# Reordered start-up of the conditioning phase and of each FFN pair: load, rounding, low-part and matmul order across four engine programs, with new start conditions for the conditioning units

A Trainium2 kernel in raw Bass, reviewed for correctness before it was run.

## The reference

~~~python
import numpy as np
import jax
import jax.numpy as jnp
def _softmax(x, axis=-1):
    return jax.nn.softmax(x, axis=axis)
def _gelu(x):
    return jax.nn.gelu(x, approximate=True)
def _silu(x):
    return jax.nn.silu(x)
def _sigmoid(x):
    return jax.nn.sigmoid(x)
def _layernorm(x, axis=-1, eps=1e-05):
    m = jnp.mean(x, axis=axis, keepdims=True)
    v = jnp.var(x, axis=axis, keepdims=True)
    return (x - m) / jnp.sqrt(v + eps)
def _scatter_add(tgt, idx, src, axis=0):
    return tgt.at[idx].add(src)
def _segment_sum(src, seg, n):
    return jax.ops.segment_sum(src, seg, n)
kernel_name = 'mk_adaln_ffn_d1_seqx_r4_b45fbd'
def setup_inputs(seed: int=0):
    np.random.seed(seed)
    _w = jnp.asarray
    def _rec_inputs():
        import jax
        import jax.numpy as jnp
        _rk = jax.random.key(seed)
        x = -0.000125 + 0.9999 * jax.random.normal(jax.random.fold_in(_rk, 1), (8, 256, 1024), jnp.float32)
        _lenS = 256 - jax.random.randint(jax.random.fold_in(_rk, 7), (8,), 0, max(1, 256 // 4) + 1, jnp.int32)
        _lenS2 = 256 - jax.random.randint(jax.random.fold_in(_rk, 8), (8,), 0, max(1, 256 // 4) + 1, jnp.int32)
        itok_B_0_23 = jax.random.randint(jax.random.fold_in(_rk, 11), (8,), 0, 24, jnp.int32)
        return (x, itok_B_0_23)
    x, itok_B_0_23 = _rec_inputs()
    def _L0_cond_setup():
        import jax, jax.numpy as jnp
        import numpy as np
        R = 16
        ALPHA = 32
        SCALING = ALPHA / R
        SLOTS = 32
        IN_F = 1024
        OUT_F = 1024
        B, T = (8, 256)
        key = jax.random.key(seed)
        k1, k2, k3, k4, k5, k6 = jax.random.split(key, 6)
        x = jax.random.normal(k1, (B, T, IN_F), dtype=jnp.float32)
        adapter_mapping = jax.random.randint(k2, (B,), 0, SLOTS, dtype=jnp.int32)
        W = jax.random.normal(k3, (OUT_F, IN_F), dtype=jnp.float32) * 0.02
        b = jax.random.normal(k4, (OUT_F,), dtype=jnp.float32) * 0.02
        lora_As = jax.random.normal(k5, (SLOTS, IN_F, R), dtype=jnp.float32) * 0.02
        lora_Bs = jax.random.normal(k6, (SLOTS, R, OUT_F), dtype=jnp.float32) * 0.02
        return {'x': x, 'adapter_mapping': adapter_mapping, 'W': W, 'b': b, 'lora_As': lora_As, 'lora_Bs': lora_Bs}
    _L0_cond_all = _L0_cond_setup()
    _L0_cond_in = {k: v for k, v in _L0_cond_all.items() if k in ('W', 'b', 'lora_As', 'lora_Bs')}
    del _L0_cond_all
    def _L0_ffn_setup():
        import jax, jax.numpy as jnp
        import numpy as np
        GROUP = 64
        def dequantize(W_q, scale, zero):
            out, half = W_q.shape
            hi = W_q >> 4 & 15
            lo = W_q & 15
            w = jnp.stack([hi, lo], axis=-1).reshape(out, half * 2).astype(scale.dtype)
            w = w.reshape(out, -1, GROUP)
            w = (w - zero[:, :, None]) * scale[:, :, None]
            return w.reshape(out, half * 2)
        key = jax.random.key(seed)
        ks = jax.random.split(key, 10)
        hidden, inter = (1024, 2752)
        B, S = (4, 256)
        x = jax.random.normal(ks[0], (B, S, hidden), dtype=jnp.float32)
        gate_Wq = jax.random.randint(ks[1], (inter, hidden // 2), 0, 64, dtype=jnp.int32)
        up_Wq = jax.random.randint(ks[2], (inter, hidden // 2), 0, 64, dtype=jnp.int32)
        down_Wq = jax.random.randint(ks[3], (hidden, inter // 2), 0, 64, dtype=jnp.int32)
        gate_scale = jax.random.uniform(ks[4], (inter, hidden // GROUP)) * 0.01 + 0.0001
        gate_zero = jax.random.uniform(ks[5], (inter, hidden // GROUP)) * 15.0
        up_scale = jax.random.uniform(ks[6], (inter, hidden // GROUP)) * 0.01 + 0.0001
        up_zero = jax.random.uniform(ks[7], (inter, hidden // GROUP)) * 15.0
        down_scale = jax.random.uniform(ks[8], (hidden, inter // GROUP)) * 0.01 + 0.0001
        down_zero = jax.random.uniform(ks[9], (hidden, inter // GROUP)) * 15.0
        return {'x': x, 'gate_Wq': gate_Wq, 'up_Wq': up_Wq, 'down_Wq': down_Wq, 'gate_scale': gate_scale, 'gate_zero': gate_zero, 'up_scale': up_scale, 'up_zero': up_zero, 'down_scale': down_scale, 'down_zero': down_zero}
    _L0_ffn_all = _L0_ffn_setup()
    _L0_ffn_in = {k: v for k, v in _L0_ffn_all.items() if k in ('gate_Wq', 'up_Wq', 'down_Wq', 'gate_scale', 'gate_zero', 'up_scale', 'up_zero', 'down_scale', 'down_zero')}
    del _L0_ffn_all
    return {'x': x, 'itok_B_0_23': itok_B_0_23, 'L0_cond_W': _L0_cond_in['W'], 'L0_cond_b': _L0_cond_in['b'], 'L0_cond_lora_As': _L0_cond_in['lora_As'], 'L0_cond_lora_Bs': _L0_cond_in['lora_Bs'], 'L0_ffn_gate_Wq': _L0_ffn_in['gate_Wq'], 'L0_ffn_up_Wq': _L0_ffn_in['up_Wq'], 'L0_ffn_down_Wq': _L0_ffn_in['down_Wq'], 'L0_ffn_gate_scale': _L0_ffn_in['gate_scale'], 'L0_ffn_gate_zero': _L0_ffn_in['gate_zero'], 'L0_ffn_up_scale': _L0_ffn_in['up_scale'], 'L0_ffn_up_zero': _L0_ffn_in['up_zero'], 'L0_ffn_down_scale': _L0_ffn_in['down_scale'], 'L0_ffn_down_zero': _L0_ffn_in['down_zero']}
def reference(x, itok_B_0_23, L0_cond_W, L0_cond_b, L0_cond_lora_As, L0_cond_lora_Bs, L0_ffn_gate_Wq, L0_ffn_up_Wq, L0_ffn_down_Wq, L0_ffn_gate_scale, L0_ffn_gate_zero, L0_ffn_up_scale, L0_ffn_up_zero, L0_ffn_down_scale, L0_ffn_down_zero):
    import jax
    import jax.numpy as jnp
    def _L0_cond_ref(x, adapter_mapping, W, b, lora_As, lora_Bs):
        import jax, jax.numpy as jnp
        import numpy as np
        R = 16
        ALPHA = 32
        SCALING = ALPHA / R
        SLOTS = 32
        IN_F = 1024
        OUT_F = 1024
        B, T = (8, 256)
        base_out = jnp.einsum('bti,oi->bto', x, W) + b
        A = lora_As[adapter_mapping]
        Bm = lora_Bs[adapter_mapping]
        lora_h = jnp.einsum('bti,bir->btr', x, A)
        lora_out = jnp.einsum('btr,bro->bto', lora_h, Bm)
        return base_out + lora_out * SCALING
    def _L0_ffn_ref(x, gate_Wq, up_Wq, down_Wq, gate_scale, gate_zero, up_scale, up_zero, down_scale, down_zero):
        import jax, jax.numpy as jnp
        import numpy as np
        GROUP = 64
        def dequantize(W_q, scale, zero):
            out, half = W_q.shape
            hi = W_q >> 4 & 15
            lo = W_q & 15
            w = jnp.stack([hi, lo], axis=-1).reshape(out, half * 2).astype(scale.dtype)
            w = w.reshape(out, -1, GROUP)
            w = (w - zero[:, :, None]) * scale[:, :, None]
            return w.reshape(out, half * 2)
        Wg = dequantize(gate_Wq, gate_scale, gate_zero)
        Wu = dequantize(up_Wq, up_scale, up_zero)
        Wd = dequantize(down_Wq, down_scale, down_zero)
        g = jnp.einsum('bsh,ih->bsi', x, Wg)
        u = jnp.einsum('bsh,ih->bsi', x, Wu)
        h = jax.nn.silu(g) * u
        return jnp.einsum('bsi,hi->bsh', h, Wd)
    x = x + _L0_ffn_ref(_L0_cond_ref(x, itok_B_0_23, L0_cond_W, L0_cond_b, L0_cond_lora_As, L0_cond_lora_Bs), L0_ffn_gate_Wq, L0_ffn_up_Wq, L0_ffn_down_Wq, L0_ffn_gate_scale, L0_ffn_gate_zero, L0_ffn_up_scale, L0_ffn_up_zero, L0_ffn_down_scale, L0_ffn_down_zero)
    return x
_drawn_inputs = setup_inputs
def setup_inputs(seed=0):
    import zlib
    import numpy as np
    out = dict(_drawn_inputs(seed))
    spreads = {}
    factors = {'L0_cond_b': 8.0}
    for name, (base, spread) in spreads.items():
        noise = np.random.default_rng([zlib.crc32(name.encode()), seed]).standard_normal(out[name].shape)
        drawn = base * np.exp(spread * noise) if base else spread * noise
        out[name] = jnp.asarray(drawn.astype(out[name].dtype))
    for name, factor in factors.items():
        out[name] = (out[name] * factor).astype(out[name].dtype)
    return out
~~~

## The kernel before

This version passed the check below.

~~~python
from contextlib import ExitStack
import concourse.bass as bass
from concourse import mybir
F32 = mybir.dt.float32
F32R = mybir.dt.float32r
I32 = mybir.dt.int32
ALU = mybir.AluOpType
ACT = mybir.ActivationFunctionType
ds = bass.ds
P = 128
D = 1024
KT = D // P
MB = KT // 2
NT = 512
BT = 256
R = 16
HALVES = 2
TN = 2
HT = TN * NT
INTER = 2752
PAIRS = INTER // (2 * P)
NPAIR = PAIRS + 1
TAIL = INTER - PAIRS * 2 * P
LASTM = TAIL - P
TAILJ = TAIL // 2
GROUPS = 16
LORA_SCALE = 2.0
SLOTS = 32
X_CHUNKS = 4
UNITS = TN * KT
GU = NPAIR * 4
UP = GU - TN
DN = TN * KT
DH = NPAIR * DN
SP_PAIR = 6
STEPS = 4 + PAIRS * SP_PAIR + 2
CR = 4
def build(nc, xT, idx, wT, bias, loraA, loraB, guq, gusz, dq, dsz, out):
    ctx = ExitStack()
    with ctx:
        def sb(name, shape, dt):
            return ctx.enter_context(nc.sbuf_tensor(name, shape, dt))
        def pb(name, shape):
            return ctx.enter_context(nc.psum_tensor(name, shape, F32))
        def sem(name):
            return ctx.enter_context(nc.semaphore(name))
        Ch = sb("Ch", [P, KT, HT], F32R)
        Cl = sb("Cl", [P, KT, HT], F32R)
        acc = sb("acc", [P, KT, HT], F32)
        Wh = sb("Wh", [P, 2, 2 * D], F32R)
        Wl = sb("Wl", [P, 2, 2 * D], F32R)
        Hh = sb("Hh", [P, 2 * TN * HT], F32R)
        Hl = sb("Hl", [P, 2 * TN * HT], F32R)
        raw = sb("raw", [P, 2, D], I32)
        sz = sb("sz", [P, 2, 2, 2, P], F32)
        rawd = sb("rawd", [P, D], I32)
        szd = sb("szd", [P, 2, D], F32)
        tmp = sb("tmp", [P, 2, D], F32)
        sg = sb("sg", [P, 2, NT], F32)
        hf = sb("hf", [P, 2, NT], F32)
        lh = sb("lh", [P, NT], F32R)
        araw = sb("araw", [P, 2, KT * R], F32)
        A = sb("A", [P, 2 * KT, 3 * R], F32R)
        unused = sb("unused", [P, 1], F32)
        bcol = sb("bcol", [P, KT], F32)
        pg = pb("pg", [P, 2, 2, NT])
        pd = pb("pd", [P, 4, NT])
        x_in = [sem(f"x_in{c}") for c in range(X_CHUNKS)]
        w_in = [sem(f"w_in{q}") for q in range(2)]
        gu_in = [sem(f"gu_in{q}") for q in range(2)]
        d_in = sem("d_in")
        a_in = sem("a_in")
        b_in = sem("b_in")
        acc_in = [sem(f"acc_in{n}") for n in range(TN)]
        bias_in = sem("bias_in")
        stored = sem("stored")
        acc_free = sem("acc_free")
        szd_zero = sem("szd_zero")
        lora_zero = sem("lora_zero")
        x_high = sem("x_high")
        a_high = sem("a_high")
        b_high = sem("b_high")
        w_high = sem("w_high")
        lh_high = sem("lh_high")
        c_high = sem("c_high")
        q_high = sem("q_high")
        h_high = sem("h_high")
        sig_done = sem("sig_done")
        set_loaded = sem("set_loaded")
        u_copied = sem("u_copied")
        x_split = sem("x_split")
        a_split = sem("a_split")
        b_split = sem("b_split")
        w_split = sem("w_split")
        lh_split = sem("lh_split")
        c_split = sem("c_split")
        gu_split = sem("gu_split")
        wd_split = sem("wd_split")
        h_split = sem("h_split")
        unpacked = sem("unpacked")
        centered = sem("centered")
        scaled = sem("scaled")
        silu_done = sem("silu_done")
        hf_done = sem("hf_done")
        added = sem("added")
        lora_mm = sem("lora_mm")
        c_mm = sem("c_mm")
        g_mm = sem("g_mm")
        u_mm = sem("u_mm")
        d_mm = sem("d_mm")
        block = ctx.enter_context(nc.Block())
        def f(ap):
            return ap.bitcast(F32)
        x_raw = [tmp[:, 0, :], tmp[:, 1, :], sg[:, :, :].rearrange("p s n -> p (s n)"),
                 hf[:, :, :].rearrange("p s n -> p (s n)")]
        def x_part(n, c):
            if n == 0 and c == 0:
                return Wl[:, 0, D:2 * D], Wl[:, 1, D:2 * D]
            return tuple(t[:, c * 2 * NT:(c + 1) * 2 * NT] for t in (Hh, Hl))
        def gu_part(t, slot, v):
            return t[:, slot, :].rearrange("p (g v n) -> p g v n", g=2, v=2)[:, :, v, :]
        def wd_part(t, tile):
            return t[:, TN * HT + tile * D:TN * HT + (tile + 1) * D]
        def h_part(t, tile, n, p0=0, p1=P):
            return t[p0:p1, tile * HT + n * NT:tile * HT + (n + 1) * NT]
        def step(j, i):
            return 4 + j * SP_PAIR + i
        @block.sync
        def _(sp):
            sp.dma_start(bcol[:, :], bias).then_inc(bias_in, 16)
            def load_gate_up(half, T, slot):
                sp.dma_start(raw[:, slot, :], guq[ds(T, 1), :, :].rearrange("t p n -> (t p) n"))\
                    .then_inc(gu_in[slot], 16)
                sp.dma_start(sz[:, slot, :, :, :].rearrange("p z g n -> p (z g n)"),
                             gusz[ds(T, 1), :, :].rearrange("t g n -> (t g) n").unsqueeze(1)
                             .broadcast_to([GROUPS, P // GROUPS, 4 * P])).then_inc(gu_in[slot], 16)
            def load_down(T):
                sp.dma_start(rawd[:, :], dq[ds(T, 1), :, :].rearrange("t p n -> (t p) n")).then_inc(d_in, 16)
                sp.dma_start(szd[:, :, :].rearrange("p z n -> p (z n)"),
                             dsz[ds(T, 1), :, :].rearrange("t g n -> (t g) n").unsqueeze(1)
                             .broadcast_to([4, P // 4, 2 * D])).then_inc(d_in, 16)
            with sp.Fori(0, HALVES) as half:
                def load_x(n, c):
                    if n > 0:
                        sp.wait_ge(x_split, half * 2 * X_CHUNKS + c + 1)
                    elif c < 2:
                        sp.wait_ge(wd_split, half * 2 * NPAIR + CR)
                    else:
                        sp.wait_ge(h_split, half * GU + CR)
                    sp.dma_start(x_raw[c], xT[ds(half * TN + n, 1), :, c * 2 * NT:(c + 1) * 2 * NT]
                                 .rearrange("t p n -> (t p) n")).then_inc(x_in[c], 16)
                def load_w(n, o):
                    i = n * KT + o
                    if i >= 2:
                        sp.wait_ge(w_split, half * UNITS + i - 1)
                    else:
                        sp.wait_ge(scaled, half * STEPS + CR)
                    sp.dma_start(f(raw[:, o % 2, :]), wT[o, :, :]).then_inc(w_in[o % 2], 16)
                def load_a(n):
                    if n > 0:
                        sp.wait_ge(a_split, half * TN + n)
                    for b in range(2):
                        sp.dma_start(araw[:, b, :], loraA[ds(adapters[n * 2 + b], 1), :, :]
                                     .rearrange("s p n -> (s p) n")).then_inc(a_in, 16)
                def load_b(n):
                    if n > 0:
                        sp.wait_ge(b_split, half * TN + n)
                    else:
                        sp.wait_ge(szd_zero, half + 1)
                    for b in range(2):
                        for r in range(0, P, 32):
                            sp.dma_start(szd[r:r + R, b, :], loraB[ds(adapters[n * 2 + b], 1), :, :]
                                         .rearrange("s p n -> (s p) n")).then_inc(b_in, 16)
                load_x(0, 0)
                adapters = [sp.value_load(idx[0:1, ds(half * TN * 2 + b, 1)], min_val=0, max_val=SLOTS - 1)
                            for b in range(TN * 2)]
                load_a(0)
                load_w(0, 0)
                for c in range(1, X_CHUNKS):
                    load_x(0, c)
                load_b(0)
                for o in range(1, 4):
                    load_w(0, o)
                for c in range(X_CHUNKS):
                    load_x(1, c)
                load_a(1)
                load_b(1)
                for o in range(4, KT):
                    load_w(0, o)
                for o in range(KT):
                    load_w(1, o)
                for t in range(2):
                    sp.wait_ge(w_split, half * UNITS + UNITS - 1 + t)
                    load_gate_up(half, t, t)
                sp.wait_ge(b_split, half * TN + TN)
                load_down(0)
                sp.wait_ge(acc_free, half + 1)
                for n in range(TN):
                    sp.dma_start(acc[:, :, n * NT:(n + 1) * NT],
                                 xT[ds(half * TN + n, 1), :, :].rearrange("t p (k c) -> (t p) k c", k=KT))\
                        .then_inc(acc_in[n], 16)
                with sp.Fori(0, PAIRS) as j:
                    for t in range(2):
                        sp.wait_ge(scaled, half * STEPS + j * SP_PAIR + 2 * t + 2 + CR)
                        load_gate_up(half, j * 2 + 2 + t, t)
                    sp.wait_ge(scaled, half * STEPS + step(j, 2) + CR)
                    load_down(j + 1)
                sp.wait_ge(scaled, half * STEPS + step(PAIRS, 1) + CR)
                load_down(NPAIR)
        @block.gpsimd
        def _(pool):
            pool.memset(f(lh[:, :]), 0.0).then_inc(lora_zero, 1)
            pool.memset(f(A[:, :, :]), 0.0).then_inc(lora_zero, 1)
            pool.sem_inc(acc_free, 1)
            with pool.Fori(0, HALVES) as half:
                for n in range(TN):
                    for q in range(2):
                        pool.wait_ge(added, half * DH + PAIRS * DN + n * KT + (q + 1) * 4 + CR)
                        pool.wait_ge(added, CR)
                        pool.dma_start(out[ds(half * TN + n, 1), :, q * 4 * NT:(q + 1) * 4 * NT]
                                       .rearrange("t p (k c) -> (t p) k c", k=4),
                                       acc[:, q * 4:(q + 1) * 4, n * NT:(n + 1) * NT]).then_inc(stored, 16)
                pool.wait_ge(stored, (half + 1) * 64)
                pool.sem_inc(acc_free, 1)
            pool.wait_ge(stored, HALVES * 64)
        @block.scalar
        def _(act):
            act.wait_ge(lora_zero, 2)
            act.activation(unused[0:1, :], f(lh[0:1, 0:1]), ACT.Sigmoid).then_inc(set_loaded, 1)
            act.wait_ge(set_loaded, 1)
            def round_to(dst, src, done, by=1):
                act.activation(dst, src, ACT.Copy).then_inc(done, by)
            with act.Fori(0, HALVES) as half:
                def round_x(n, c):
                    if n == 0:
                        if c == 0:
                            act.wait_ge(g_mm, half * GU + CR)
                        elif c == 1:
                            act.wait_ge(d_mm, half * DH + CR)
                    elif c == 1:
                        act.wait_ge(c_mm, half * UNITS + KT)
                    act.wait_ge(x_in[c], (half * TN + n + 1) * 16)
                    round_to(x_part(n, c)[0], x_raw[c], x_high)
                def round_w(n, o):
                    i = n * KT + o
                    if i >= 2:
                        act.wait_ge(c_mm, half * UNITS + i - 1)
                    elif i == 0:
                        act.wait_ge(g_mm, half * GU + CR)
                    act.wait_ge(w_in[o % 2], (half * KT + i // 2 + 1) * 16)
                    round_to(Wh[:, o % 2, 0:D], f(raw[:, o % 2, :]), w_high)
                def round_a(n):
                    if n > 0:
                        act.wait_ge(lora_mm, half * TN + n)
                    act.wait_ge(a_in, (half * TN + n + 1) * 32)
                    round_to(A[:, :, 0:R], araw[:, :, :].rearrange("p b (k r) -> p (b k) r", r=R), a_high)
                def round_b(n):
                    act.wait_ge(b_in, (half * TN + n + 1) * 128)
                    for b in range(2):
                        round_to(Wh[:, b, D:2 * D], szd[:, b, :], b_high)
                def evac(n, o):
                    act.wait_ge(c_mm, half * UNITS + n * KT + o + 1)
                    act.activation(Ch[:, o, n * NT:(n + 1) * NT], pd[:, o % 4, :], ACT.Identity,
                                   bias=bcol[:, o:o + 1]).then_inc(c_high, 1)
                def evac_lora(n):
                    act.wait_ge(lora_mm, half * TN + n + 1)
                    for r, of in ((0, 0), (64, 0), (96, 32)):
                        act.activation(lh[r:r + R, :].rearrange("p (b n) -> p b n", b=2), pg[of:of + R, 0, :, 0:BT],
                                       ACT.Copy, scale=LORA_SCALE).then_inc(lh_high, 1)
                round_x(0, 0)
                round_a(0)
                round_w(0, 0)
                for c in range(1, X_CHUNKS):
                    round_x(0, c)
                round_b(0)
                round_w(0, 1)
                evac_lora(0)
                act.wait_ge(bias_in, 16)
                for o in range(KT - 2):
                    evac(0, o)
                    round_w(0, o + 2)
                    if o == 3:
                        round_x(1, 0)
                        round_a(1)
                evac(0, KT - 2)
                round_w(1, 0)
                for c in range(1, X_CHUNKS):
                    round_x(1, c)
                evac(0, KT - 1)
                round_b(1)
                round_w(1, 1)
                evac_lora(1)
                for o in range(KT - 2):
                    evac(1, o)
                    round_w(1, o + 2)
                evac(1, KT - 2)
                def round_q(v, dst, src):
                    act.wait_ge(scaled, half * STEPS + v + 1 + CR)
                    round_to(dst, src, q_high, 2)
                def round_gate_up(v0, t):
                    for v in range(2):
                        round_q(v0 + v, gu_part(Wh, t, v), tmp[:, v, :].rearrange("p (g n) -> p g n", g=2))
                def sigmoid(j, u):
                    act.wait_ge(g_mm, half * GU + j * 4 + u + 1 + CR)
                    act.activation(sg[:, u % 2, :], pg[:, u % 2, 0, :], ACT.Sigmoid).then_inc(sig_done, 1)
                def round_h(j, u):
                    act.wait_ge(hf_done, half * GU + j * 4 + u + 1)
                    round_to(h_part(Hh, u // 2, u % 2), hf[:, u % 2, :], h_high)
                for g in range(2):
                    act.wait_ge(c_mm, half * UNITS + UNITS - 1 + g)
                    for v in range(2):
                        act.wait_ge(scaled, half * STEPS + v + 1 + CR)
                        round_to(gu_part(Wh, 0, v)[:, g, :], tmp[:, v, g * NT:(g + 1) * NT], q_high)
                evac(1, KT - 1)
                round_gate_up(2, 1)
                with act.Fori(0, PAIRS) as j:
                    act.wait_ge(d_mm, half * DH + j * DN + CR)
                    round_q(step(j, 0), wd_part(Hh, 0), tmp[:, 0, :])
                    sigmoid(j, 0)
                    round_q(step(j, 1), wd_part(Hh, 1), tmp[:, 1, :])
                    round_h(j, 0)
                    sigmoid(j, 1)
                    round_h(j, 1)
                    act.wait_ge(u_mm, half * UP + j * 4 + 2)
                    round_gate_up(step(j, 2), 0)
                    sigmoid(j, 2)
                    round_h(j, 2)
                    sigmoid(j, 3)
                    round_h(j, 3)
                    act.wait_ge(u_mm, half * UP + j * 4 + 4)
                    round_gate_up(step(j, 4), 1)
                j = PAIRS
                act.wait_ge(d_mm, half * DH + j * DN + CR)
                round_q(step(j, 0), wd_part(Hh, 0), tmp[:, 0, :])
                sigmoid(j, 0)
                round_h(j, 0)
                round_q(step(j, 1), wd_part(Hh, 1), tmp[:, 1, :])
                sigmoid(j, 1)
                round_h(j, 1)
                for n in range(TN):
                    act.wait_ge(g_mm, half * GU + j * 4 + 2 + n + 1 + CR)
                    act.activation(sg[0:LASTM, n, :], pg[0:LASTM, n, 0, :], ACT.Sigmoid).then_inc(sig_done, 1)
                    act.activation(hf[0:LASTM, n, :], pg[LASTM:P, n, 0, :], ACT.Copy).then_inc(u_copied, 1)
                    act.wait_ge(hf_done, half * GU + j * 4 + 2 + n + 1)
                    round_to(h_part(Hh, 1, n, 0, LASTM), hf[0:LASTM, n, :], h_high)
        @block.vector
        def _(dve):
            dve.sem_inc(scaled, CR)
            dve.sem_inc(wd_split, CR)
            dve.sem_inc(added, CR)
            dve.sem_inc(h_split, CR)
            dve.memset(szd[:, :, :], 0.0).then_inc(szd_zero, 1)
            def low(dst, src, high, done, by=1):
                dve.tensor_tensor(dst, src, high, ALU.subtract).then_inc(done, by)
            with dve.Fori(0, HALVES) as half:
                def dequantise(v, parts, zeros, scales, shape, q, tmp_read):
                    dve.wait_ge(*tmp_read)
                    for i, (p0, p1, packed, high) in enumerate(parts):
                        dst = tmp[p0:p1, q, :].bitcast(I32)
                        if high:
                            ins = dve.tensor_scalar(dst, packed, 4, 15, ALU.arith_shift_right, ALU.bitwise_and)
                        else:
                            ins = dve.tensor_scalar(dst, packed, 15, None, ALU.bitwise_and)
                        if i == len(parts) - 1:
                            ins.then_inc(unpacked, 1)
                    dve.wait_ge(unpacked, half * STEPS + v + 1)
                    dve.tensor_tensor(shape(tmp[:, q, :]), shape(tmp[:, q, :].bitcast(I32)), zeros, ALU.subtract)\
                       .then_inc(centered, 1)
                    dve.wait_ge(centered, half * STEPS + v + 1)
                    dve.tensor_tensor(shape(tmp[:, q, :]), shape(tmp[:, q, :]), scales, ALU.mult).then_inc(scaled, 1)
                def dequantise_gate_up(v, slot, nib, landed, tmp_read):
                    if nib == 0:
                        dve.wait_ge(gu_in[slot], landed)
                    zs = [sz[:, slot, i, :, :].unsqueeze(2).broadcast_to([P, 2, MB, P]) for i in range(2)]
                    dequantise(v, [(0, P, raw[:, slot, :], nib == 0)], zs[0], zs[1],
                               lambda a: a.rearrange("p (g m c) -> p g m c", g=2, m=MB), nib, tmp_read)
                def low_gate_up(v, t, nib):
                    dve.wait_ge(q_high, half * 2 * STEPS + 2 * v + 2)
                    low(gu_part(Wl, t, nib), tmp[:, nib, :].rearrange("p (g n) -> p g n", g=2),
                        f(gu_part(Wh, t, nib)), gu_split, 2)
                def low_wd(v, tile):
                    dve.wait_ge(q_high, half * 2 * STEPS + 2 * v + 2)
                    low(wd_part(Hl, tile), tmp[:, tile, :], f(wd_part(Hh, tile)), wd_split)
                def flat(a):
                    return a
                def low_x(n, c):
                    dve.wait_ge(x_high, half * 2 * X_CHUNKS + n * X_CHUNKS + c + 1)
                    high, rest = x_part(n, c)
                    low(rest, x_raw[c], f(high), x_split)
                def low_w(n, o):
                    dve.wait_ge(w_high, half * UNITS + n * KT + o + 1)
                    low(Wl[:, o % 2, 0:D], f(raw[:, o % 2, :]), f(Wh[:, o % 2, 0:D]), w_split)
                def low_a(n):
                    dve.wait_ge(a_high, half * TN + n + 1)
                    low(A[:, :, 2 * R:3 * R], araw[:, :, :].rearrange("p b (k r) -> p (b k) r", r=R),
                        f(A[:, :, 0:R]), a_split)
                def low_b(n):
                    dve.wait_ge(b_high, (half * TN + n + 1) * 2)
                    low(Wh[64:64 + R, :, D:2 * D], szd[64:64 + R, :, :], f(Wh[64:64 + R, :, D:2 * D]), b_split)
                def low_lora(n):
                    dve.wait_ge(lh_high, (half * TN + n + 1) * 3)
                    dve.scalar_tensor_tensor(lh[32:32 + R, :].rearrange("p (b n) -> p b n", b=2),
                                             pg[0:R, 0, :, 0:BT], LORA_SCALE,
                                             f(lh[0:R, :]).rearrange("p (b n) -> p b n", b=2),
                                             op0=ALU.mult, op1=ALU.subtract).then_inc(lh_split, 1)
                def low_c(n, o):
                    dve.wait_ge(c_high, half * UNITS + n * KT + o + 1)
                    dve.scalar_tensor_tensor(Cl[:, o, n * NT:(n + 1) * NT], pd[:, o % 4, :],
                                             bcol[:, o:o + 1], f(Ch[:, o, n * NT:(n + 1) * NT]),
                                             op0=ALU.add, op1=ALU.subtract).then_inc(c_split, 1)
                low_x(0, 0)
                low_a(0)
                low_w(0, 0)
                for c in range(1, X_CHUNKS):
                    low_x(0, c)
                low_b(0)
                low_w(0, 1)
                low_lora(0)
                for o in range(KT - 2):
                    low_c(0, o)
                    low_w(0, o + 2)
                    if o == 3:
                        low_x(1, 0)
                        low_a(1)
                low_c(0, KT - 2)
                low_w(1, 0)
                for c in range(1, X_CHUNKS):
                    low_x(1, c)
                low_c(0, KT - 1)
                low_b(1)
                low_w(1, 1)
                low_lora(1)
                for o in range(KT - 2):
                    low_c(1, o)
                    low_w(1, o + 2)
                first = (half * NPAIR + 1) * 32
                dequantise_gate_up(0, 0, 0, first, (x_split, half * 2 * X_CHUNKS + X_CHUNKS + 1))
                low_c(1, KT - 2)
                dequantise_gate_up(1, 0, 1, first, (x_split, half * 2 * X_CHUNKS + X_CHUNKS + 2))
                for g in range(2):
                    for v in range(2):
                        dve.wait_ge(q_high, half * 2 * STEPS + g * 2 + v + 1)
                        low(gu_part(Wl, 0, v)[:, g, :], tmp[:, v, g * NT:(g + 1) * NT],
                            f(gu_part(Wh, 0, v)[:, g, :]), gu_split)
                low_c(1, KT - 1)
                dequantise_gate_up(2, 1, 0, first, (gu_split, half * 2 * GU + 3))
                dequantise_gate_up(3, 1, 1, first, (gu_split, half * 2 * GU + 4))
                low_gate_up(2, 1, 0)
                low_gate_up(3, 1, 1)
                def make_h(j, u):
                    s = u % 2
                    dve.wait_ge(sig_done, half * GU + j * 4 + u + 1)
                    dve.tensor_tensor(sg[:, s, :], pg[:, s, 0, :], sg[:, s, :], ALU.mult).then_inc(silu_done, 1)
                    dve.wait_ge(u_mm, half * UP + j * 4 + u + 1)
                    dve.wait_ge(silu_done, half * GU + j * 4 + u + 1)
                    dve.tensor_tensor(hf[:, s, :], pg[:, s, 1, :], sg[:, s, :], ALU.mult).then_inc(hf_done, 1)
                def low_h(j, u):
                    dve.wait_ge(h_high, half * GU + j * 4 + u + 1)
                    low(h_part(Hl, u // 2, u % 2), hf[:, u % 2, :], f(h_part(Hh, u // 2, u % 2)), h_split)
                def add(j, n, m):
                    i = n * KT + m
                    if m == 0:
                        dve.wait_ge(acc_in[n], (half + 1) * 16)
                    dve.wait_ge(d_mm, half * DH + j * DN + i + 1 + CR)
                    a = acc[:, m, n * NT:(n + 1) * NT]
                    dve.tensor_tensor(a, a, pd[:, i % 4, :], ALU.add).then_inc(added, 1)
                with dve.Fori(0, PAIRS) as j:
                    dve.wait_ge(d_in, (half * (NPAIR + 1) + j + 1) * 32)
                    dequantise(step(j, 0), [(0, P, rawd[:, :], True)], szd[:, 0, :], szd[:, 1, :], flat, 0,
                               (gu_split, half * 2 * GU + j * 8 + 6))
                    dequantise(step(j, 1), [(0, P, rawd[:, :], False)], szd[:, 0, :], szd[:, 1, :], flat, 1,
                               (gu_split, half * 2 * GU + j * 8 + 8))
                    low_wd(step(j, 0), 0)
                    low_wd(step(j, 1), 1)
                    make_h(j, 0)
                    low_h(j, 0)
                    landed = (half * NPAIR + j + 2) * 32
                    dequantise_gate_up(step(j, 2), 0, 0, landed, (wd_split, half * 2 * NPAIR + 2 * j + 1 + CR))
                    dequantise_gate_up(step(j, 3), 0, 1, landed, (wd_split, half * 2 * NPAIR + 2 * j + 2 + CR))
                    make_h(j, 1)
                    low_h(j, 1)
                    low_gate_up(step(j, 2), 0, 0)
                    low_gate_up(step(j, 3), 0, 1)
                    dequantise_gate_up(step(j, 4), 1, 0, landed, (gu_split, half * 2 * GU + j * 8 + 10))
                    dequantise_gate_up(step(j, 5), 1, 1, landed, (gu_split, half * 2 * GU + j * 8 + 12))
                    make_h(j, 2)
                    low_h(j, 2)
                    make_h(j, 3)
                    low_h(j, 3)
                    for n in range(TN):
                        for m in range(KT):
                            add(j, n, m)
                            if n == 0 and m < 2:
                                low_gate_up(step(j, 4 + m), 1, m)
                j = PAIRS
                dve.wait_ge(d_in, (half * (NPAIR + 1) + j + 1) * 32)
                dequantise(step(j, 0), [(0, TAILJ, rawd[0:TAILJ, :], True), (TAILJ, P, rawd[TAILJ:P, :], False)],
                           szd[:, 0, :], szd[:, 1, :], flat, 0, (gu_split, half * 2 * GU + 2 * GU - 2))
                low_wd(step(j, 0), 0)
                make_h(j, 0)
                low_h(j, 0)
                dve.wait_ge(d_in, (half * (NPAIR + 1) + j + 2) * 32)
                dequantise(step(j, 1), [(0, P, rawd[:, :], False)], szd[:, 0, :], szd[:, 1, :], flat, 1,
                           (gu_split, half * 2 * GU + 2 * GU))
                low_wd(step(j, 1), 1)
                make_h(j, 1)
                low_h(j, 1)
                dve.wait_ge(scaled, half * STEPS + STEPS + CR)
                dve.memset(szd[:, :, :], 0.0).then_inc(szd_zero, 1)
                for n in range(TN):
                    i = half * GU + j * 4 + 2 + n + 1
                    dve.wait_ge(sig_done, i)
                    dve.tensor_tensor(sg[0:LASTM, n, :], pg[0:LASTM, n, 0, :], sg[0:LASTM, n, :], ALU.mult)\
                       .then_inc(silu_done, 1)
                    dve.wait_ge(silu_done, i)
                    dve.wait_ge(u_copied, half * TN + n + 1)
                    dve.tensor_tensor(hf[0:LASTM, n, :], hf[0:LASTM, n, :], sg[0:LASTM, n, :], ALU.mult)\
                       .then_inc(hf_done, 1)
                    dve.wait_ge(h_high, i)
                    low(h_part(Hh, 1, n, LASTM, P), hf[0:LASTM, n, :], f(h_part(Hh, 1, n, 0, LASTM)), h_split)
                for n in range(TN):
                    for m in range(KT):
                        add(j, n, m)
        @block.tensor
        def _(pe):
            pe.sem_inc(d_mm, CR)
            pe.sem_inc(g_mm, CR)
            with pe.Fori(0, HALVES) as half:
                def lora_in(n, c):
                    for k in (2 * c, 2 * c + 1):
                        for b in range(2):
                            cols = slice((k % 2) * NT + b * BT, (k % 2) * NT + (b + 1) * BT)
                            xh, xl = (t[:, cols] for t in x_part(n, c))
                            pe.matmul(pg[0:3 * R, 0, b, 0:BT], A[:, b * KT + k, :], xh, start=(k == 0), stop=False)
                            last = pe.matmul(pg[0:3 * R, 0, b, 0:BT], A[:, b * KT + k, :], xl, start=False,
                                             stop=(k == KT - 1))
                    return last
                def lora_out(m):
                    for b in range(2):
                        pe.matmul(pd[:, m % 4, b * BT:(b + 1) * BT], Wh[:, b, D + m * P:D + (m + 1) * P],
                                  lh[:, b * BT:(b + 1) * BT], start=False, stop=False)
                def cond_unit(n, m, c):
                    for k in (2 * c, 2 * c + 1):
                        wh, wl = (t[:, m % 2, k * P:(k + 1) * P] for t in (Wh, Wl))
                        xh, xl = (t[:, (k % 2) * NT:(k % 2 + 1) * NT] for t in x_part(n, c))
                        if k == KT - 1:
                            lora_out(m)
                        pe.matmul(pd[:, m % 4, :], wh, xh, start=(k == 0), stop=False)
                        pe.matmul(pd[:, m % 4, :], wh, xl, start=False, stop=False)
                        last = pe.matmul(pd[:, m % 4, :], wl, xh, start=False, stop=(k == KT - 1))
                    return last
                for n in range(TN):
                    pe.wait_ge(h_split, half * GU + CR)
                    pe.wait_ge(a_split, half * TN + n + 1)
                    for c in range(X_CHUNKS):
                        pe.wait_ge(x_split, half * 2 * X_CHUNKS + n * X_CHUNKS + c + 1)
                        last = lora_in(n, c)
                        if c == X_CHUNKS - 1:
                            last.then_inc(lora_mm, 1)
                            cond_unit(n, 0, c - 1)
                            pe.wait_ge(b_split, half * TN + n + 1)
                            pe.wait_ge(lh_split, half * TN + n + 1)
                            cond_unit(n, 0, c).then_inc(c_mm, 1)
                        elif c < X_CHUNKS - 2:
                            if c == 0:
                                pe.wait_ge(w_split, half * UNITS + n * KT + 1)
                                if n == 0:
                                    pe.wait_ge(added, half * DH + CR)
                                else:
                                    pe.wait_ge(c_split, half * UNITS + n * KT - 3)
                            cond_unit(n, 0, c)
                    for m in range(1, KT):
                        i = n * KT + m
                        if i >= 4:
                            pe.wait_ge(c_split, half * UNITS + i - 3)
                        pe.wait_ge(w_split, half * UNITS + i + 1)
                        for c in range(X_CHUNKS):
                            last = cond_unit(n, m, c)
                        last.then_inc(c_mm, 1)
                def project(j, t, n, g):
                    o = pg[:, n, g, :]
                    for k in range(KT):
                        if g == 0 and n == 0 and k % MB == 0:
                            pe.wait_ge(gu_split, half * 2 * GU + j * 8 + t * 4 + (k // MB + 1) * 2)
                        wh, wl = (w[:, t, g * D + k * P:g * D + (k + 1) * P] for w in (Wh, Wl))
                        cs = slice(n * NT, (n + 1) * NT)
                        pe.matmul(o, wh, Ch[:, k, cs], start=(k == 0), stop=False)
                        pe.matmul(o, wh, Cl[:, k, cs], start=False, stop=False)
                        last = pe.matmul(o, wl, Ch[:, k, cs], start=False, stop=(k == KT - 1))
                    return last
                def gate_up_unit(j, t, n):
                    u = t * TN + n
                    pe.wait_ge(h_split, half * GU + j * 4 + u - 1 + CR)
                    if t == 0:
                        pe.wait_ge(c_split, half * UNITS + (n + 1) * KT)
                    project(j, t, n, 0).then_inc(g_mm, 1)
                    project(j, t, n, 1).then_inc(u_mm, 1)
                def down(j, terms):
                    for n in range(TN):
                        pe.wait_ge(h_split, half * GU + j * 4 + 3 + n + CR)
                        if n == 0:
                            pe.wait_ge(wd_split, half * 2 * NPAIR + j * 2 + 2 + CR)
                        for m in range(KT):
                            i = n * KT + m
                            pe.wait_ge(added, half * DH + j * DN + i - 3 + CR)
                            for a, (w, h, tile) in enumerate(terms):
                                lo = TN * HT + tile * D + m * P
                                last = pe.matmul(pd[:, i % 4, :], w[:, lo:lo + P], h_part(h, tile, n),
                                                 start=(a == 0), stop=(a == len(terms) - 1))
                            last.then_inc(d_mm, 1)
                with pe.Fori(0, PAIRS) as j:
                    for t in range(2):
                        for n in range(TN):
                            gate_up_unit(j, t, n)
                    down(j, [(w, h, t) for t in range(2) for w, h in ((Hh, Hh), (Hh, Hl), (Hl, Hh))])
                j = PAIRS
                for n in range(TN):
                    gate_up_unit(j, 0, n)
                for n in range(TN):
                    pe.wait_ge(h_split, half * GU + j * 4 + 2 + n - 1 + CR)
                    project(j, 1, n, 0).then_inc(g_mm, 1)
                down(j, [(Hh, Hh, 0), (Hh, Hl, 0), (Hl, Hh, 0), (Hh, Hh, 1), (Hl, Hh, 1)])
def kernel(x, itok_B_0_23, L0_cond_W, L0_cond_b, L0_cond_lora_As, L0_cond_lora_Bs,
           L0_ffn_gate_Wq, L0_ffn_up_Wq, L0_ffn_down_Wq, L0_ffn_gate_scale, L0_ffn_gate_zero,
           L0_ffn_up_scale, L0_ffn_up_zero, L0_ffn_down_scale, L0_ffn_down_zero):
    import numpy as np
    import concourse.bacc as bacc
    from concourse.bass_utils import run_bass_kernel_spmd
    def c_rows(a):
        a = a.reshape(*a.shape[:-1], GROUPS, MB, 8, 2)
        lead = tuple(range(a.ndim - 4))
        return a.transpose(*lead, *(len(lead) + i for i in (3, 1, 0, 2)))
    def inter_tiles(a):
        main = a[:PAIRS * 2 * P].reshape(PAIRS, P, 2, -1).transpose(0, 2, 1, 3).reshape(2 * PAIRS, P, -1)
        tail = a[PAIRS * 2 * P:].reshape(TAILJ, 2, -1)
        return [*main, np.concatenate([tail[:, 0], tail[:P - TAILJ, 1]]), tail[P - TAILJ:, 1]]
    def gate_up(g, u):
        g, u = inter_tiles(g), inter_tiles(u)
        last = np.concatenate([g[-1], u[-1]])
        return np.stack([np.stack([a, b]) for a, b in zip(g[:-1], u[:-1])] + [np.stack([last, last])])
    x = np.asarray(x)
    xT = x.reshape(HALVES * TN, NT, KT, P).transpose(0, 3, 2, 1).reshape(HALVES * TN, P, KT * NT)
    W = np.asarray(L0_cond_W)
    wT = c_rows(W.T).reshape(KT, P, 2 * MB, P).transpose(2, 1, 0, 3).reshape(KT, P, D)
    bias = c_rows(np.asarray(L0_cond_b)).reshape(KT, P).T
    loraA = np.asarray(L0_cond_lora_As).reshape(SLOTS, KT, P, R).transpose(0, 2, 1, 3).reshape(SLOTS, P, KT * R)
    loraB = c_rows(np.asarray(L0_cond_lora_Bs)).reshape(SLOTS, R, D)
    guq = gate_up(np.asarray(L0_ffn_gate_Wq), np.asarray(L0_ffn_up_Wq))
    guq = guq.reshape(-1, 2, P, GROUPS, MB, 8).transpose(0, 3, 5, 1, 4, 2).reshape(-1, P, D)
    gz = gate_up(np.asarray(L0_ffn_gate_zero), np.asarray(L0_ffn_up_zero))
    gs = gate_up(np.asarray(L0_ffn_gate_scale), np.asarray(L0_ffn_up_scale))
    gusz = np.stack([gz, gs], axis=1).transpose(0, 4, 1, 2, 3).reshape(-1, GROUPS, 4 * P)
    dqT = np.asarray(L0_ffn_down_Wq).T
    tail = dqT[PAIRS * P:]
    dq = np.concatenate([dqT[:PAIRS * P].reshape(PAIRS, P, D),
                         np.concatenate([tail, tail[:P - TAILJ]])[None],
                         np.concatenate([tail[P - TAILJ:], tail[P - TAILJ:]])[None]])
    z, s = np.asarray(L0_ffn_down_zero).T, np.asarray(L0_ffn_down_scale).T
    zs = np.stack([z, s], axis=1).reshape(-1, 2 * D)
    t = 4 * PAIRS
    dsz = np.concatenate([zs[:t].reshape(PAIRS, 4, 2 * D), np.stack([zs[t], zs[t + 1], zs[t + 2], zs[t]])[None],
                          np.stack([zs[t + 1], zs[t + 2], zs[t + 1], zs[t + 2]])[None]])
    nc = bacc.Bacc("TRN2", target_bir_lowering=False, num_devices=1)
    arrays = {"xT": xT, "idx": np.asarray(itok_B_0_23).reshape(1, -1), "wT": wT, "bias": bias, "loraA": loraA,
              "loraB": loraB, "guq": guq, "gusz": gusz, "dq": dq, "dsz": dsz}
    arrays = {n: np.ascontiguousarray(a) for n, a in arrays.items()}
    args = [nc.dram_tensor(n, a.shape, mybir.dt.from_np(a.dtype), kind="ExternalInput").ap()
            for n, a in arrays.items()]
    out = nc.dram_tensor("outT", xT.shape, F32, kind="ExternalOutput").ap()
    build(nc, *args, out)
    r = run_bass_kernel_spmd(nc, [arrays], core_ids=[0])
    y = r.results[0]["outT"].reshape(HALVES * TN, P, KT, NT)
    return y.transpose(0, 3, 2, 1).reshape(x.shape)
~~~

## The change

The change shortens PE's wait at the start of each half. The first weight tile and the second x chunk are loaded, rounded and split earlier, so unit 0 of the conditioning matmul can begin before the LoRA A operand is ready. Unit 1 is started while the LoRA intermediate is being evacuated, so PE has work until `lh_split` arrives.
Weight rounding now precedes the evacuation that waits for the same unit, and the last low parts of C are deferred behind the first dequantisation steps. In the pair loop, the first h tile is finished before the second down-weight tile is dequantised. PE's start condition for units 0 to 3 becomes per bank instead of waiting for every addition of the previous half.

~~~diff
--- before.py
+++ after.py
@@ -171,16 +171,18 @@
                         for r in range(0, P, 32):
                             sp.dma_start(szd[r:r + R, b, :], loraB[ds(adapters[n * 2 + b], 1), :, :]
                                          .rearrange("s p n -> (s p) n")).then_inc(b_in, 16)
                 load_x(0, 0)
+                load_w(0, 0)
+                load_x(0, 1)
                 adapters = [sp.value_load(idx[0:1, ds(half * TN * 2 + b, 1)], min_val=0, max_val=SLOTS - 1)
                             for b in range(TN * 2)]
                 load_a(0)
-                load_w(0, 0)
-                for c in range(1, X_CHUNKS):
-                    load_x(0, c)
+                load_x(0, 2)
+                load_x(0, 3)
+                load_w(0, 1)
                 load_b(0)
-                for o in range(1, 4):
+                for o in range(2, 4):
                     load_w(0, o)
                 for c in range(X_CHUNKS):
                     load_x(1, c)
                 load_a(1)
@@ -267,33 +269,34 @@
                     for r, of in ((0, 0), (64, 0), (96, 32)):
                         act.activation(lh[r:r + R, :].rearrange("p (b n) -> p b n", b=2), pg[of:of + R, 0, :, 0:BT],
                                        ACT.Copy, scale=LORA_SCALE).then_inc(lh_high, 1)
                 round_x(0, 0)
+                round_w(0, 0)
+                round_x(0, 1)
                 round_a(0)
-                round_w(0, 0)
-                for c in range(1, X_CHUNKS):
-                    round_x(0, c)
+                round_x(0, 2)
+                round_x(0, 3)
+                round_w(0, 1)
                 round_b(0)
-                round_w(0, 1)
                 evac_lora(0)
                 act.wait_ge(bias_in, 16)
                 for o in range(KT - 2):
+                    round_w(0, o + 2)
                     evac(0, o)
-                    round_w(0, o + 2)
                     if o == 3:
                         round_x(1, 0)
                         round_a(1)
                 evac(0, KT - 2)
                 round_w(1, 0)
                 for c in range(1, X_CHUNKS):
                     round_x(1, c)
                 evac(0, KT - 1)
+                round_w(1, 1)
                 round_b(1)
-                round_w(1, 1)
                 evac_lora(1)
                 for o in range(KT - 2):
+                    round_w(1, o + 2)
                     evac(1, o)
-                    round_w(1, o + 2)
                 evac(1, KT - 2)
                 def round_q(v, dst, src):
                     act.wait_ge(scaled, half * STEPS + v + 1 + CR)
                     round_to(dst, src, q_high, 2)
@@ -316,10 +319,10 @@
                 with act.Fori(0, PAIRS) as j:
                     act.wait_ge(d_mm, half * DH + j * DN + CR)
                     round_q(step(j, 0), wd_part(Hh, 0), tmp[:, 0, :])
                     sigmoid(j, 0)
+                    round_h(j, 0)
                     round_q(step(j, 1), wd_part(Hh, 1), tmp[:, 1, :])
-                    round_h(j, 0)
                     sigmoid(j, 1)
                     round_h(j, 1)
                     act.wait_ge(u_mm, half * UP + j * 4 + 2)
                     round_gate_up(step(j, 2), 0)
@@ -408,41 +411,44 @@
                     dve.scalar_tensor_tensor(Cl[:, o, n * NT:(n + 1) * NT], pd[:, o % 4, :],
                                              bcol[:, o:o + 1], f(Ch[:, o, n * NT:(n + 1) * NT]),
                                              op0=ALU.add, op1=ALU.subtract).then_inc(c_split, 1)
                 low_x(0, 0)
+                low_w(0, 0)
+                low_x(0, 1)
                 low_a(0)
-                low_w(0, 0)
-                for c in range(1, X_CHUNKS):
-                    low_x(0, c)
+                low_x(0, 2)
+                low_x(0, 3)
+                low_w(0, 1)
                 low_b(0)
-                low_w(0, 1)
                 low_lora(0)
                 for o in range(KT - 2):
+                    low_w(0, o + 2)
                     low_c(0, o)
-                    low_w(0, o + 2)
                     if o == 3:
                         low_x(1, 0)
                         low_a(1)
                 low_c(0, KT - 2)
                 low_w(1, 0)
                 for c in range(1, X_CHUNKS):
                     low_x(1, c)
                 low_c(0, KT - 1)
+                low_w(1, 1)
                 low_b(1)
-                low_w(1, 1)
                 low_lora(1)
-                for o in range(KT - 2):
+                for o in range(KT - 3):
+                    low_w(1, o + 2)
                     low_c(1, o)
-                    low_w(1, o + 2)
+                low_w(1, KT - 1)
                 first = (half * NPAIR + 1) * 32
                 dequantise_gate_up(0, 0, 0, first, (x_split, half * 2 * X_CHUNKS + X_CHUNKS + 1))
-                low_c(1, KT - 2)
                 dequantise_gate_up(1, 0, 1, first, (x_split, half * 2 * X_CHUNKS + X_CHUNKS + 2))
+                low_c(1, KT - 3)
                 for g in range(2):
                     for v in range(2):
                         dve.wait_ge(q_high, half * 2 * STEPS + g * 2 + v + 1)
                         low(gu_part(Wl, 0, v)[:, g, :], tmp[:, v, g * NT:(g + 1) * NT],
                             f(gu_part(Wh, 0, v)[:, g, :]), gu_split)
+                low_c(1, KT - 2)
                 low_c(1, KT - 1)
                 dequantise_gate_up(2, 1, 0, first, (gu_split, half * 2 * GU + 3))
                 dequantise_gate_up(3, 1, 1, first, (gu_split, half * 2 * GU + 4))
                 low_gate_up(2, 1, 0)
@@ -467,14 +473,14 @@
                 with dve.Fori(0, PAIRS) as j:
                     dve.wait_ge(d_in, (half * (NPAIR + 1) + j + 1) * 32)
                     dequantise(step(j, 0), [(0, P, rawd[:, :], True)], szd[:, 0, :], szd[:, 1, :], flat, 0,
                                (gu_split, half * 2 * GU + j * 8 + 6))
+                    low_wd(step(j, 0), 0)
+                    make_h(j, 0)
+                    low_h(j, 0)
                     dequantise(step(j, 1), [(0, P, rawd[:, :], False)], szd[:, 0, :], szd[:, 1, :], flat, 1,
                                (gu_split, half * 2 * GU + j * 8 + 8))
-                    low_wd(step(j, 0), 0)
                     low_wd(step(j, 1), 1)
-                    make_h(j, 0)
-                    low_h(j, 0)
                     landed = (half * NPAIR + j + 2) * 32
                     dequantise_gate_up(step(j, 2), 0, 0, landed, (wd_split, half * 2 * NPAIR + 2 * j + 1 + CR))
                     dequantise_gate_up(step(j, 3), 0, 1, landed, (wd_split, half * 2 * NPAIR + 2 * j + 2 + CR))
                     make_h(j, 1)
@@ -548,33 +554,50 @@
                         pe.matmul(pd[:, m % 4, :], wh, xh, start=(k == 0), stop=False)
                         pe.matmul(pd[:, m % 4, :], wh, xl, start=False, stop=False)
                         last = pe.matmul(pd[:, m % 4, :], wl, xh, start=False, stop=(k == KT - 1))
                     return last
-                for n in range(TN):
-                    pe.wait_ge(h_split, half * GU + CR)
-                    pe.wait_ge(a_split, half * TN + n + 1)
-                    for c in range(X_CHUNKS):
+                def unit_may_start(n, m):
+                    i = n * KT + m
+                    if i < 4:
+                        pe.wait_ge(added, half * DH + i - 3 + CR)
+                    else:
+                        pe.wait_ge(c_split, half * UNITS + i - 3)
+                    pe.wait_ge(w_split, half * UNITS + i + 1)
+                for n in range(TN):
+                    def x_ready(c):
                         pe.wait_ge(x_split, half * 2 * X_CHUNKS + n * X_CHUNKS + c + 1)
-                        last = lora_in(n, c)
-                        if c == X_CHUNKS - 1:
-                            last.then_inc(lora_mm, 1)
-                            cond_unit(n, 0, c - 1)
-                            pe.wait_ge(b_split, half * TN + n + 1)
-                            pe.wait_ge(lh_split, half * TN + n + 1)
-                            cond_unit(n, 0, c).then_inc(c_mm, 1)
-                        elif c < X_CHUNKS - 2:
-                            if c == 0:
-                                pe.wait_ge(w_split, half * UNITS + n * KT + 1)
-                                if n == 0:
-                                    pe.wait_ge(added, half * DH + CR)
-                                else:
-                                    pe.wait_ge(c_split, half * UNITS + n * KT - 3)
-                            cond_unit(n, 0, c)
-                    for m in range(1, KT):
-                        i = n * KT + m
-                        if i >= 4:
-                            pe.wait_ge(c_split, half * UNITS + i - 3)
-                        pe.wait_ge(w_split, half * UNITS + i + 1)
+                    def lora_may_start():
+                        pe.wait_ge(h_split, half * GU + CR)
+                        pe.wait_ge(a_split, half * TN + n + 1)
+                    unit_may_start(n, 0)
+                    x_ready(0)
+                    cond_unit(n, 0, 0)
+                    if n == 0:
+                        x_ready(1)
+                        cond_unit(n, 0, 1)
+                        lora_may_start()
+                        lora_in(n, 0)
+                        lora_in(n, 1)
+                    else:
+                        lora_may_start()
+                        lora_in(n, 0)
+                        x_ready(1)
+                        cond_unit(n, 0, 1)
+                        lora_in(n, 1)
+                    x_ready(2)
+                    cond_unit(n, 0, 2)
+                    lora_in(n, 2)
+                    x_ready(3)
+                    lora_in(n, 3).then_inc(lora_mm, 1)
+                    unit_may_start(n, 1)
+                    for c in range(3):
+                        cond_unit(n, 1, c)
+                    pe.wait_ge(b_split, half * TN + n + 1)
+                    pe.wait_ge(lh_split, half * TN + n + 1)
+                    cond_unit(n, 0, 3).then_inc(c_mm, 1)
+                    cond_unit(n, 1, 3).then_inc(c_mm, 1)
+                    for m in range(2, KT):
+                        unit_may_start(n, m)
                         for c in range(X_CHUNKS):
                             last = cond_unit(n, m, c)
                         last.then_inc(c_mm, 1)
                 def project(j, t, n, g):
~~~

## The check

The check is the build for the chip, then a run in the instruction-level simulator with its race detector on. The run must end, and the outputs must be finite and agree with the reference within bounds. The ways it can end:

A. it passes
B. a data race: two accesses to the same memory (SBUF, PSUM or DRAM) that nothing orders, a PSUM bank conflict among them
C. a semaphore race: a wait that different increments can meet, or an increment or clear that is not ordered with a wait and can change what the wait sees
D. deadlock or hang: instructions wait on each other for ever, whether the build finds the cycle, the simulator stops, or the run times out
E. NaN or inf turns up in an output or on the way
F. wrong values: finite, but they differ from the reference by more than the check allows
G. a read of memory that was never written or still holds another tile's data, or an access out of bounds
H. the build refuses the kernel: no space, an operand or instruction that the hardware rules do not allow, or a check of the builder such as low-precision accumulation
I. the chip stops the program with an error

## The review, before the run

Constants: UNITS=16, GU=44, DH=176, DN=16, STEPS=66, CR=4.

**PD banks across halves (largest relaxation).** PE used to wait for `added >= half*176+4`. Now unit i<4 waits for `half * DH + i - 3 + CR`. In half 1 that is 177, 178, 179 and 180, or 173 to 176 real additions. Addition 173 is the last pair's i=12, which reads bank 0, and the next three read banks 1 to 3. Each unit therefore waits for the last reader of its own bank. `w_split >= 17` also follows all of the old half's additions in DVE order.

**Two open groups.** Bank 0 keeps a partial sum while `lora_in` writes `pg` and unit 1 writes bank 1. By the Trainium skill's page "PSUM — Partial Sum Buffer", a first matmul clears bits only in its own bank, so neither group disturbs the other. Every chunk of units 0 and 1 is issued once, in k order. `lora_out` still runs only at k=7, after the `b_split` and `lh_split` waits.

**LoRA accumulator `pg`.** For n=0, `lora_may_start` waits for `h_split >= half*44+4`, so the previous half's readers are done. For n=1, PE has already waited for `lh_split` of n=0, which `low_lora` signals after ACT's three copies.

**Progress of unit 1.** It needs `w_split >= half*16+n*8+2`. For n=0, `round_w(0, 1)` and `low_w(0, 1)` need no `c_mm` and precede `evac_lora(0)` and `low_lora(0)`. For n=1, `round_w(1, 1)` needs `c_mm >= 8`, already reached. `low_w(1, 1)` precedes `low_b(1)` and `low_lora(1)`. SP loads w1 before `load_b(0)`. No cycle.

**Weight slots.** `round_w(n,o)` waits for `c_mm >= i-1`, so unit i-2 has left the slot. `load_w` waits for `w_split >= i-1`. Putting `round_w(0, o + 2)` before `evac(0, o)` adds no dependency, since both wait for the same `c_mm` value. `round_b(1)` still follows `evac(0, KT - 1)`, hence `c_mm >= 8`, before it replaces B in `Wh`.

**Deferred `low_c`.** The DVE loop does o=0..4, then `low_w(1, 7)`, and later `low_c(1,5)`, `(1,6)` and `(1,7)`. All eight appear, in order. Unit 15 needs `c_split >= 12`, and 13 are done before DVE waits for `gu_in`. SP issues that load at `w_split >= 15`, already reached. The first `q_high` values need `scaled` from the two dequantisations and `c_mm` 15 and 16, none of which needs the deferred work. The gate/up projection of n=1 waits for `c_split` 16. The next writer of `pd` is `down`, behind later `wd_split` and `h_split` signals.

**Scratch reuse.** The first two dequantisations overwrite `tmp` only after `x_split` 5 and 6. In half 1, `tmp` waits for `wd_split` 26, `sg` and `hf` for `h_split` 48, and `raw` for `scaled` 70. `x_part(1,0)` lies in the first 1024 columns of `Hh`/`Hl`, unused by n=0. Later chunks wait for `c_mm >= 8`.

**Pair loop.** ACT: q0, sigmoid 0, h0, q1. DVE: dequantise 0, `low_wd` 0, `make_h` 0, `low_h` 0, dequantise 1. `round_h(j,0)` needs `u_mm` from `gate_up_unit(j,0,0)`, which waits for `c_split` and the earlier h and gate/up splits, not for this pair's down weights. The orders of `q_high`, `scaled`, `wd_split` and `h_split` are unchanged, so cumulative waits still name the same events. `make_h(j,0)` uses `pg` slot 0, and ACT's sigmoid 1 reads slot 1.

**Semaphores.** The changed compute semaphores each have one incrementing engine. A DMA semaphore's next load waits until the previous data was consumed. The half-0 `added` waits of 1 to 4 are met by `sem_inc(added, CR)`.

**Shapes and numerics.** Operands, dtypes and accumulation order within each output group are unchanged. The zeroed rows of `lh`, `A` and `szd` keep their ordering.

Least trusted: the half boundary, where `unit_may_start` replaces a whole-phase wait. The bank numbers close it.

A 93%, B 2%, C 1%, D 2%, E 0.3%, F 0.7%, G 0.5%, H 0.4%, I 0.1%

Forecast: A.

## The result

The version passed the check.

## Which parts matter

Each of these was run through the same check:

- the change without its part at lines 175 to 175 (from `adapters = [sp.value_load(idx[0:1, ds(half * TN * 2 + b, 1)], min_val=`) of the kernel before: deadlocked ("DeadlockException: Deadlock detected! / simulate(): machine quiescent with 7 timeline(s) still parked — deadlock: /   core 0 I-186: parked on SemWait { wait: SyncWait { sync_type: semaphore, id: 132, ant_name: Some("w_split"), wait_mode: sem_ge_reg, wait_value: None, wait_reg: Some("SP_tmp_183") }, receive_overhead_ns: 0 }")
- the change without its part at lines 178 to 276 (from `load_w(0, 0)`) of the kernel before: failed with a data race ("RaceCondition: Single-core race (core 0) / WRITE(raw) without proper synchronization with prior op WRITE(raw) that updates w_in0 to 16, but this WRITE only waited on w_in0 >= 0. Both are SDMA packets (numbered per (queue, engine) ring, over the whole run, in the order their producers registered them): prior is packets on HWDGE queue of SP (qSPDynamicHW) engines 0,1,2,3,4,5,6,7,8,9,10,11,12,13,14,15 (#2 on engine 0); current is packets on HWDGE queue of SP (qSPDynamicHW) engines 0,1,2,3,4,5,6,7,8,9,10,11,12,13,14,15 (#6 on engine 0): same ring (engine 0),")
- the change without its part at lines 471 to 576 (from `dequantise(step(j, 1), [(0, P, rawd[:, :], False)], szd[:, 0, :], szd[`) of the kernel before: deadlocked ("DeadlockException: Deadlock detected! / simulate(): machine quiescent with 7 timeline(s) still parked — deadlock: /   core 0 I-1161: parked on SemWait { wait: SyncWait { sync_type: semaphore, id: 124, ant_name: Some("q_high"), wait_mode: sem_ge_reg, wait_value: None, wait_reg: Some("DVE_tmp_1158") }, receive_overhead_ns: 7 }")

## Why

The change moves work and waits in four of the five in-order programs; GpSimd's is unchanged. It passes because each moved piece still has its partner in a compatible place. Three runs with a part left out test some of that pairing; the rest stands on the code alone.

**Start-up loads.** SP now issues `load_w(0, 0)` and `load_x(0, 1)` before `adapters`, and the old calls after `load_a(0)` are gone.

With the insertion left out, nothing loads weight tile 0 or x chunk 1 for n=0. In code order SP passes `load_w(0, 1)` and `load_b(0)`, then waits in `load_w(0, 2)` for `w_split` to reach 1. ACT stands at `round_w(0, 0)` for `w_in[0]`, and DVE's `low_w(0, 0)` waits for ACT's `w_high`. The next DMA that raises `w_in[0]` is the one behind SP's own wait. The run reported SP parked on `w_split`.

With the old text from `load_w(0, 0)` onward kept (the same part also keeps ACT's old start-up order), tile 0 is loaded twice. For i < 2 the only guard is `sp.wait_ge(scaled, half * STEPS + CR)`, which does not order the second write after the first. The detector reported two writes of `raw` with the later one having waited only on `w_in0 >= 0`. Counted from zero in SP's order (bias, x, w, x, two A loads, w), the two weight loads are #2 and #6, as in the message.

**Pair loop.** ACT now does q0, sigmoid 0, `round_h(j, 0)`, q1. DVE does `low_wd` 0, `make_h(j, 0)`, `low_h(j, 0)`, then the second dequantisation and `low_wd` 1.

With the DVE and PE parts left out, DVE's old order has `low_wd(step(j, 1), 1)` before `make_h(j, 0)`. On ACT, `round_h(j, 0)` stands before q1. DVE waits for `q_high` from q1; ACT stands earlier, in `round_h(j, 0)`, for `hf_done` from `make_h(j, 0)`, which DVE has not reached. On the first trip DVE needs `q_high` 12 while 10 is all that has been given. The run parked on `q_high`; the message does not print the line or the value, so those come from following the code. The tail pair already used the new order in the version before.

**Units 0 and 1 open together.** They use `pd` banks 0 and 1, and `lora_in` uses `pg`, so no group's first matmul clears another's bank. `unit_may_start(n, 1)` stands before the matmul that gives unit 0's `c_mm`. So `round_w(0, 1)` and `low_w(0, 1)` must come before any wait for `c_mm` 1, and they do: `evac_lora(0)` and the loop follow. Moving either behind `evac(0, 0)` or `low_c(0, 0)` would close a cycle (not run).

**Reuse of `pd`.** In the second half, each unit i below 4 waits for addition i − 3 + 176, the last reader of its bank; in the first half `sem_inc(added, CR)` meets the wait. `low_w(0, 0)` of the second half also follows those additions on DVE. Between units, `c_split` covers both readers, because `low_c` waits for `c_high`.

**Deferred `low_c`.** Unit 15 needs `c_split` 12, and DVE has given 14 before its first `q_high` wait of that phase (13 before the dequantisation, then `low_c(1, 5)`). That wait group needs `c_mm` 16. Deferring `low_c(1, 3)` to `low_c(1, 5)` behind it as well would leave `c_split` at 11 and deadlock (not run). The gate/up wait for `c_split` 16 keeps `down` off the banks until all of C is split.

**Not settled.** No run isolates PE's new order, the relaxed `added` wait, the weight-before-evacuation swaps or the deferred `low_c`. The third run removed the PE part along with DVE's pair order, so it says nothing about PE by itself.

## On a chip

The pass shows neither that the new order shortens PE's wait on a chip nor by how much; nothing shown measures it. The PSUM page of the Trainium skill says that overlapping accesses by two engines to one bank and quadrant raise an error on hardware; what keeps PE, ACT and DVE apart on the `pd` banks here is the code's `c_mm`, `c_high`, `c_split`, `d_mm` and `added` waits.

## The review in hindsight

The forecast was right. The steps that carried it were the pair-loop trace, "ACT: q0, sigmoid 0, h0, q1. DVE: dequantise 0, `low_wd` 0, `make_h` 0, `low_h` 0, dequantise 1", and the bank count for `unit_may_start`. The third run confirms that the ACT and DVE orders in that trace belong together.

There are two gaps. Putting `round_w(0, o + 2)` before `evac(0, o)` does add a dependency: `round_w` also waits for `w_in`, so the evacuation now stands behind that load too; the pass shows that no cycle follows. The other gap concerns the loads. The review checked that every chunk of units 0 and 1 is multiplied once and that all eight `low_c` calls appear, but made no such list for SP's loads. On the order of the start-up loads it says that SP loads w1 before `load_b(0)`. The first two runs show that a lost `load_w(0, 0)` deadlocks and a doubled one is a race. A list of SP's calls (x0, w0, x1, A, x2, x3, w1, B, w2, w3) would have closed that point.

The pair-loop paragraph was right for the version reviewed; it does not add that ACT's new order would deadlock with DVE's old one.

## What to carry to other kernels

When work is moved in a kernel of in-order engine programs with hand-written semaphores, list every moved call in each program and check that it is issued exactly once: here a dropped load deadlocked and a doubled load raced. When one engine's order changes, walk the partner engine's order beside it: the ACT order without the matching DVE order deadlocked. A guard that covers only the previous phase, such as the `scaled` wait on the first two weight loads, does not order a second write in the same phase.
